# A change to a kernel

A Trainium2 kernel in raw Bass. Each change is traced through the code before it is run; then its result is given, and at the end why.

## The inputs

From the reference program:

~~~python
kernel_name = 'mk_seq_preln_d1_jaxref_r4_f75eec'
_drawn_inputs = setup_inputs
def setup_inputs(seed: int=0):
    np.random.seed(seed)
    _w = jnp.asarray
    def _L0_attn_setup():
        import jax, jax.numpy as jnp
        import numpy as np
        D_IN = 256
        D_OUT = 256
        key = jax.random.key(seed)
        kx, kq, kk, kv = jax.random.split(key, 4)
        x = jax.random.normal(kx, (4, 512, D_IN), dtype=jnp.float32)
        s = 1.0 / np.sqrt(D_IN)
        Wq = jax.random.uniform(kq, (D_IN, D_OUT), jnp.float32, -s, s)
        Wk = jax.random.uniform(kk, (D_IN, D_OUT), jnp.float32, -s, s)
        Wv = jax.random.uniform(kv, (D_IN, D_OUT), jnp.float32, -s, s)
        return {'x': x, 'Wq': Wq, 'Wk': Wk, 'Wv': Wv}
    _L0_attn_in = _L0_attn_setup()
    def _L0_ffn_setup():
        import jax, jax.numpy as jnp
        import numpy as np
        B, S, H = (2, 512, 256)
        E_ROUTED = 8
        TOP_K = 2
        I = 512
        key = jax.random.key(seed)
        ks = jax.random.split(key, 9)
        s = 0.02
        return {'x': jax.random.normal(ks[0], (B, S, H), dtype=jnp.float32), 'shared_gate': jax.random.normal(ks[1], (I, H), dtype=jnp.float32) * s, 'shared_up': jax.random.normal(ks[2], (I, H), dtype=jnp.float32) * s, 'shared_down': jax.random.normal(ks[3], (H, I), dtype=jnp.float32) * s, 'gate_w': jax.random.normal(ks[4], (E_ROUTED, H, I), dtype=jnp.float32) * s, 'up_w': jax.random.normal(ks[5], (E_ROUTED, H, I), dtype=jnp.float32) * s, 'down_w': jax.random.normal(ks[6], (E_ROUTED, I, H), dtype=jnp.float32) * s, 'router_w': jax.random.normal(ks[7], (E_ROUTED, H), dtype=jnp.float32) * s, 'routing_bias': jnp.zeros((E_ROUTED,), dtype=jnp.float32)}
    _L0_ffn_in = _L0_ffn_setup()
    _d = {'L0_attn_x': _L0_attn_in['x'], 'L0_attn_Wq': _L0_attn_in['Wq'], 'L0_attn_Wk': _L0_attn_in['Wk'], 'L0_attn_Wv': _L0_attn_in['Wv'], 'L0_ffn_shared_gate': _L0_ffn_in['shared_gate'], 'L0_ffn_shared_up': _L0_ffn_in['shared_up'], 'L0_ffn_shared_down': _L0_ffn_in['shared_down'], 'L0_ffn_gate_w': _L0_ffn_in['gate_w'], 'L0_ffn_up_w': _L0_ffn_in['up_w'], 'L0_ffn_down_w': _L0_ffn_in['down_w'], 'L0_ffn_router_w': _L0_ffn_in['router_w'], 'L0_ffn_routing_bias': _L0_ffn_in['routing_bias']}
    _x0 = _d['L0_attn_x']
    _d['L0_attn_x'] = jax.random.normal(jax.random.fold_in(jax.random.key(seed), 1), (8, 512, 256), dtype=_x0.dtype)
    del _x0
    return _d
def setup_inputs(seed=0):
    import zlib
    import numpy as np
    out = dict(_drawn_inputs(seed))
    spreads = {'L0_ffn_routing_bias': (0.0, 0.8)}
    factors = {'L0_ffn_gate_w': 3.398,
     'L0_ffn_up_w': 3.355,
     'L0_ffn_down_w': 3.355,
     'L0_ffn_router_w': 3.923,
     'L0_ffn_shared_gate': 2.858,
     'L0_ffn_shared_up': 2.692,
     'L0_ffn_shared_down': 2.703}
    for name, (base, spread) in spreads.items():
        noise = np.random.default_rng([zlib.crc32(name.encode()), seed]).standard_normal(out[name].shape)
        drawn = base * np.exp(spread * noise) if base else spread * noise
        out[name] = jnp.asarray(drawn.astype(out[name].dtype))
    for name, factor in factors.items():
        out[name] = (out[name] * factor).astype(out[name].dtype)
    return out
~~~

## The kernel

This version passes the check below. Parts that the changes do not touch are left out, as marked.

~~~python
from contextlib import ExitStack
import concourse.bass as bass
from concourse import mybir
F32 = mybir.dt.float32
F16 = mybir.dt.float16
BF16 = mybir.dt.bfloat16
I32 = mybir.dt.int32
ALU = mybir.AluOpType
ACT = mybir.ActivationFunctionType
X = mybir.AxisListType.X
ds = bass.ds
P = 128
B, S, D = 8, 512, 256
T = B * S
E, TOPK, I = 8, 2, 512
NB = S // P
KD = D // P
KI = I // P
NP = NB * (NB + 1) // 2
TT = 256
BLOCKS = (TOPK * T - E) // P + E
PAIRS = (TOPK * T // P - E) // 2
SINGLES = BLOCKS - 2 * PAIRS
TILES = PAIRS + (SINGLES + 1) // 2
TAB = PAIRS + SINGLES
EPS = 1e-5
WS = 16.0
NEG = -1e30
FAR = float(1 << 20)
MAT = KD * I
WJ = 3 * MAT
CH = WJ // 4
CHUNKS = 4
REG = T + P
SPARE = E * REG
ROWS = (E + 1) * REG
RW = 2 * D + 2 * (1 + E)
RC = RW // 2
SHARED = T // TT
assert PAIRS % 2 == 0 and TILES % 2 == 0 and SINGLES % 2 == 1
def wait(eng, sem, value):
    if isinstance(value, int) and value <= 0:
        return
    eng.wait_ge(sem, value)
def gate(eng, sem, value, passed):
    if isinstance(value, int) and value <= 0:
        return
    eng.wait_ge(sem, value)
    eng.sem_inc(passed, 1)
class Chain:
    def __init__(self, eng, sem, per, run):
        self.eng, self.sem, self.per, self.run, self.k = eng, sem, per, run, 0
    def then(self, ins):
        ins.then_inc(self.sem, 1)
        self.k += 1
        assert self.k <= self.per
        return ins
    def last(self):
        self.eng.wait_ge(self.sem, self.run * self.per + self.k)
def build(nc, x, wq_t, wk_t, wv, w_all, router, bias, out):
    with ExitStack() as ctx:
        ctx.enter_context(nc.allow_low_precision(reason="sums of whole numbers below 2^24, written as int32"))
        def sb(name, width, dt):
            return ctx.enter_context(nc.sbuf_tensor(name, [P, width], dt))
        def sem(name):
            return ctx.enter_context(nc.semaphore(name))
        rows = nc.dram_tensor("rows", [ROWS, RC], I32, kind="Internal").ap()
# ... lines 68 to 73 left out
        xn32 = sb("xn32", NB * D, F32)
# ... lines 75 to 83 left out
        th = sb("th", 2 * 2 * TT, F32)
# ... lines 85 to 122 left out
        aux = sb("aux", 2 * 2 * (1 + E), I32)
        start_tab = sb("start_tab", TAB + 2, I32)
        w_tab = sb("w_tab", TAB + 2, I32)
        ti = sb("ti", 2 * E, I32)
        tneg = sb("tneg", TAB, F32)
        xt = xn2t
        ysb = p32
        tabs = phl[:, :].bitcast(F32)
        tio, oh, ot = (tabs[:, i * PAIRS * E:(i + 1) * PAIRS * E] for i in range(3))
        tf = tabs[:, 3 * PAIRS * E:3 * PAIRS * E + 10 * E]
        tsum = tabs[:, 3 * PAIRS * E + 10 * E:3 * PAIRS * E + 10 * E + 2 * PAIRS]
        bank = [ctx.enter_context(nc.psum_tensor(f"bank{i}", [P, 512], F32)) for i in range(8)]
        G, U, Y = [bank[0], bank[2]], [bank[1], bank[3]], bank[4]
        PT0, PT1, PT2 = bank[5], bank[6], bank[7]
        T_BANK, V_BANK, S_BANK, PV_BANK = (PT0, PT1), (PT2, U[1]), (G[1], PT0, PT1, PT2), (PT1, PT2)
        PX_BANK = PT0
# ... lines 139 to 180 left out
        gu_mm = sem("gu_mm")
        f_tanh, f_sg, f_h, f_hi, f_lo = sem("f_tanh"), sem("f_sg"), sem("f_h"), sem("f_hi"), sem("f_lo")
        dn_mm = sem("dn_mm")
        y_read = sem("y_read")
        xt_in = [sem("xt_in0"), sem("xt_in1")]
        ax_in = [sem("ax_in0"), sem("ax_in1")]
        y_out = sem("y_out")
        out_done = sem("out_done")
        sp_past, pool_past, dve_past, act_past = (sem(f"{n}_past") for n in ("sp", "pool", "dve", "act"))
        R_STEPS = 13
        LN1_STEPS, LN2_STEPS = 7, 6
        T_STEPS, T2_STEPS = 19, 16
        ZERO_ROWS, ROWS_PER = 16, TOPK * NB * 16
        R_MASK = 7
        AX_LAST = 8 * PAIRS + 16 * (TILES - 2 - PAIRS)
        AW = 2 * (1 + E)
        def at(q):
            return q * (q + 1) // 2
        P32_AT, PHL_AT = (0, P, 4 * P, 0), (0, 8 * P, 2 * P, 8 * P)
        def blk(t3):
            return t3.rearrange("p (n d) -> p n d", n=NB)
        def w_ap(j, part, off, n):
            return w[:, ds(j * (2 * WJ) + (part * WJ + off), n)]
        PASSES = ((0, 0), (0, 1), (1, 0))
        block = ctx.enter_context(nc.Block())
        @block.sync
        def _(sp):
# ... lines 208 to 218 left out
            def w_load(chunk, slot):
                gate(sp, w_lo, chunk - 1, sp_past)
                sp.dma_start(wst[:, slot * CH:(slot + 1) * CH],
                             w_all[:, ds(chunk * CH, CH)]).then_inc(w_in[slot], 16)
            w_load(0, 0)
            w_load(1, 1)
            def x_load(b, done):
                sp.dma_start(blk(x1[:, b * NB * D:(b + 1) * NB * D]),
                             x[b * S:(b + 1) * S, :].rearrange("(n p) d -> p n d", p=P)).then_inc(done, 16)
            x_load(1, x_second)
            def xn_transpose(b):
                gate(sp, s_mm, NB * b, sp_past)
                gate(sp, xn_lo, b + 1, sp_past)
                sp.dma_start_transpose(xnt[:, :].rearrange("p (n r) -> p n r", r=P),
                                       xnrow[:, :]).then_inc(xnt_in, 16)
# ... lines 234 to 238 left out
            def out_base(b):
                gate(sp, y_read, 2 * b + 2, sp_past)
                sp.dma_start(out[ds(b * S, S), :].rearrange("(n p) d -> p n d", p=P),
                             blk(x1[:, ds(b * (NB * D), NB * D)])).then_inc(out_done, 16)
# ... lines 243 to 288 left out
            def free_rows(read):
                gate(sp, gu_mm, read, sp_past)
            def free_aux(used):
                gate(sp, y_out, used, sp_past)
            def load_tile(n, slot, read, used):
                row = sp.value_load(start_tab[0:1, ds(n, 1)], min_val=0, max_val=ROWS - TT)
                free_rows(read)
                sp.dma_start_transpose(
                    xt[:, slot * 4 * TT:(slot + 1) * 4 * TT].rearrange("p (c r) -> p c r", r=TT),
                    rows[ds(row, TT), 0:D].bitcast(F16)).then_inc(xt_in[slot], 16)
                free_aux(used)
                sp.dma_start(aux[:, slot * AW:(slot + 1) * AW].rearrange("p (a c) -> p a c", a=2),
                             rows[ds(row, TT), D:RC].rearrange("(a p) c -> p a c", p=P)
                             ).then_inc(ax_in[slot], 16)
            def load_blocks(n, slot, entry, blocks=2):
                found = [sp.value_load(start_tab[0:1, ds(entry + a, 1)], min_val=0, max_val=ROWS - P)
                         for a in range(blocks)]
                free_rows(n * 2 + (2 * SHARED - 2))
                for a, row in enumerate(found):
                    sp.dma_start_transpose(
                        xt[:, (slot * 2 + a) * 4 * P:(slot * 2 + a + 1) * 4 * P].rearrange("p (c r) -> p c r", r=P),
                        rows[ds(row, P), 0:D].bitcast(F16)).then_inc(xt_in[slot], 16)
                free_aux(n * 32 - 32)
                for a, row in enumerate(found):
                    sp.dma_start(aux[:, (slot * 2 + a) * (1 + E):(slot * 2 + a + 1) * (1 + E)],
                                 rows[ds(row, P), D:RC]).then_inc(ax_in[slot], 16)
            sp.wait_ge(tab, T_STEPS)
            sp.wait_ge(rows_in, ZERO_ROWS + B * ROWS_PER)
            load_tile(0, 0, 2 * SHARED - 4, 0)
# ... lines 318 to 320 left out
                for s in range(2):
                    load_tile(n + s, s, n * 2 + (2 * SHARED - 2 + 2 * s), n * 32 - (32 - 32 * s))
            sp.wait_ge(tab2, T2_STEPS)
            with sp.Fori(PAIRS, TILES - 2, 2) as n:
                for s in range(2):
                    load_blocks(n + s, s, n * 2 + (2 * s - PAIRS))
            load_blocks(TILES - 2, 0, TAB - 3)
            load_blocks(TILES - 1, 1, TAB - 1, blocks=1)
            sp.wait_ge(y_out, 32 * TILES - 16)
        @block.gpsimd
        def _(pool):
            cc = nc.gpsimd
            steps = [0]
            def const(ins):
                ins.then_inc(c_rdy, 1)
                steps[0] += 1
            def const_wait():
                pool.wait_ge(c_rdy, steps[0])
            const(cc.iota(tokidx[:, :], pattern=[[P, B * NB]], base=0, channel_multiplier=1))
            pool.wait_ge(c_dve, 1)
            cc.iota(xrow[0][:, 0:RW].bitcast(I32)[:, D:D + 1], pattern=[[0, 1]], base=T,
                    channel_multiplier=1).then_inc(c_pad, 1)
# ... lines 343 to 361 left out
            def rstd_of(i, lns, steps, run, rdy):
                pool.wait_ge(lns, run * steps + 6)
                cc.tensor_tensor(rstd[i][:, :], ve[i][:, :], halves[:, :], ALU.pow).then_inc(rdy, 1)
            def xn_low(b):
                pool.wait_ge(xn_hi, b + 1)
                cc.tensor_tensor(xnrow[:, :].rearrange("p (n c) -> p n c", n=NB)[:, :, D:2 * D], blk(xn32[:, :]),
                                 xnrow[:, :].rearrange("p (n c) -> p n c", n=NB)[:, :, 0:D],
                                 ALU.subtract).then_inc(xn_lo, 1)
            def w_low(g, slot, j, c):
                gate(pool, w_hi, g + 1, pool_past)
                cc.tensor_tensor(w[:, ds(j * (2 * WJ) + (WJ + c * CH), CH)], wst[:, slot * CH:(slot + 1) * CH],
                                 w[:, ds(j * (2 * WJ) + c * CH, CH)], ALU.subtract).then_inc(w_lo, 1)
            def put_idx(b, par):
                if par == 0:
                    pool.wait_ge(rows_in, ZERO_ROWS)
                cc.tensor_copy(xrow[par][:, :].bitcast(I32).rearrange("p (n c) -> p n c", n=NB)[:, :, D],
                               tokidx[:, ds(b * NB, NB)]).then_inc(idx_put, 1)
            def scatter(b, par, k):
                gate(pool, sidx_rdy, b + 1, pool_past)
                gate(pool, xrow_in, b * 16 + 16, pool_past)
                gate(pool, idx_put, b + 1, pool_past)
                for n in range(NB):
                    cc.indirect_dma_start(
                        rows, bass.IndirectOffsetOnAxis(ap=sidx[:, k * NB + n:k * NB + n + 1], axis=0),
                        xrow[par][:, n * RW:(n + 1) * RW].bitcast(I32), None).then_inc(rows_in, 16)
# ... lines 387 to 422 left out
            for q in range(NB):
                pool.wait_ge(pt_in[q], 16 * B)
            cc.iota(tio.rearrange("p (t e) -> p t e", t=PAIRS), pattern=[[1, PAIRS], [0, E]],
                    base=0, channel_multiplier=0, **imp).then_inc(tio_rdy, 1)
            put_idx(B - 1, (B - 1) % 2)
            for k in range(TOPK):
                scatter(B - 1, (B - 1) % 2, k)
            def y_add(n, slot, cnt, single=False, blocks=2):
                gate(pool, y_read, n + (SHARED + 1), pool_past)
                gate(pool, ax_in[slot], cnt, pool_past)
                for a in range(blocks):
                    if a == 0 or single:
                        gate(pool, y_out, n * 32 + 16 * a, pool_past)
                    cc.indirect_dma_start(
                        out, bass.IndirectOffsetOnAxis(
                            ap=aux[:, slot * AW + a * (1 + E):slot * AW + a * (1 + E) + 1], axis=0),
                        ysb[:, (slot * 2 + a) * D:(slot * 2 + a + 1) * D], None,
                        compute_op=ALU.add).then_inc(y_out, 16)
            pool.wait_ge(out_done, 16 * B)
            pool.wait_ge(dump_in, 16)
            y_add(0, 0, 16)
            with pool.Fori(1, PAIRS - 1, 2) as n:
                for s in range(2):
                    y_add(n + s, (1 + s) % 2, n * 8 + (8 + 16 * s))
            y_add(PAIRS - 1, 1, 8 * PAIRS)
            with pool.Fori(PAIRS, TILES - 2, 2) as n:
                for s in range(2):
                    y_add(n + s, s, n * 16 + (32 - 8 * PAIRS), single=True)
            y_add(TILES - 2, 0, AX_LAST + 32, single=True)
            y_add(TILES - 1, 1, AX_LAST + 16, blocks=1)
        @block.scalar
        def _(act):
            a = nc.scalar
            def copy(o, i, scale=1.0):
                return a.activation(o, i, ACT.Copy, scale=scale)
            def w_split(g, slot, cnt, j, c):
                piece = wst[:, slot * CH:(slot + 1) * CH]
                act.wait_ge(w_in[slot], cnt)
                copy(piece, piece, WS).then_inc(w_scaled, 1)
                gate(act, w_scaled, g + 1, act_past)
                copy(w[:, ds(j * (2 * WJ) + c * CH, CH)], piece).then_inc(w_hi, 1)
            def xn_normalise(b):
                gate(act, ln1, b * LN1_STEPS + LN1_STEPS, act_past)
# ... lines 466 to 473 left out
            def xn_high(b):
                act.wait_ge(xn_put, b + 1)
                if isinstance(b, int) and b < 2:
                    wait(act, xnt_in, 16 * b)
                else:
                    gate(act, xn2t_in, 32 * b - 32, act_past)
                    act.wait_ge(xrow_in, 16 * b - 16)
                copy(xnrow[:, :].rearrange("p (n c) -> p n c", n=NB)[:, :, 0:D], blk(xn32[:, :])).then_inc(xn_hi, 1)
# ... lines 482 to 491 left out
            def ffn_half(t, half, inline=False):
                tanh(t, half, inline)
                split_h(t, half, inline)
            def tanh(t, half, inline=False):
                act.wait_ge(gu_mm, t * 2 + half + 1)
                if not inline:
                    act.wait_ge(f_lo, t * 2 - 2 + half + 1)
                a.activation(th[:, half * 512:(half + 1) * 512], G[half][:, :], ACT.Tanh,
                             scale=0.5 / WS).then_inc(f_tanh, 1)
            def split_h(t, half, inline=False):
                act.wait_ge(f_h, t * 2 + half + 1)
                if not inline:
                    act.wait_ge(dn_mm, t * 2 - 2 + half + 1)
                copy(h[:, half * 512:(half + 1) * 512], th[:, half * 512:(half + 1) * 512]).then_inc(f_hi, 1)
            def xn2_high(b, par, h2):
                if h2 == 0:
                    act.wait_ge(xnt_in, 16 * B if isinstance(b, int) and b == B - 1 else 16 * b + 32)
                act.wait_ge(xn2_put, NB * b + 2 * h2 + 2)
                copy(xnrow[:, :].rearrange("p (n c) -> p n c", n=NB)[:, 2 * h2:2 * h2 + 2, 0:D],
                     blk(xn32[:, :])[:, 2 * h2:2 * h2 + 2]).then_inc(xn2_hi, 1)
# ... lines 512 to 580 left out
            act.wait_ge(lg_read, B)
            a.activation(ez[:, :], z[:, :], ACT.Exp, scale=-1.0).then_inc(r_exp, 1)
            for t in (SHARED - 2, SHARED - 1):
                for half in range(2):
                    ffn_half(t, half)
            def y_copy(n, slot, cnt, free, single=False, blocks=2):
                entries = [n * 2 + (a - PAIRS) for a in range(blocks)] if single else [n]
                found = [act.value_load(w_tab[0:1, ds(i, 1)], min_val=0, max_val=E) for i in entries]
                gate(act, ax_in[slot], cnt, act_past)
                gate(act, y_out, free, act_past)
                gate(act, dn_mm, n * 2 + (2 * SHARED + blocks), act_past)
                for c in range(blocks):
                    j = found[c if single else 0]
                    ins = a.activation(ysb[:, (slot * 2 + c) * D:(slot * 2 + c + 1) * D], Y[:, c * D:(c + 1) * D],
                                       ACT.Copy, scale=aux[:, :].bitcast(F32)[
                                           :, ds(j + (slot * AW + c * (1 + E)), 1)])
                ins.then_inc(y_read, 1)
            def tile(n, before=None, single=False, halves_=2):
                ffn_half(n + SHARED, 0)
                if before is not None:
                    y_copy(n - 1, *before, single=single)
                if halves_ == 2:
                    ffn_half(n + SHARED, 1)
            act.wait_ge(tab, T_STEPS)
            tile(0)
            tile(1, (0, 16, 0))
            tile(2, (1, 16, 0))
            with act.Fori(3, PAIRS - 1, 2) as n:
                for s in range(2):
                    tile(n + s, (s, n * 8 + 8, n * 32 - (64 - 32 * s)))
            for n in (PAIRS - 1, PAIRS):
                tile(n, ((n - 1) % 2, 16 * ((n - 1) // 2 + 1), 32 * (n - 2)))
            act.wait_ge(tab2, T2_STEPS)
            with act.Fori(PAIRS + 1, TILES - 1, 2) as n:
                for s in range(2):
                    tile(n + s, (s, n * 16 + (16 - 8 * PAIRS), n * 32 - (64 - 32 * s)), single=True)
            n = TILES - 1
            tile(n, (0, AX_LAST + 32, 32 * (n - 2)), single=True, halves_=1)
            y_copy(n, 1, AX_LAST + 16, 32 * (n - 1), single=True, blocks=1)
        @block.vector
        def _(dve):
            d = nc.vector
# ... lines 623 to 625 left out
            d.memset(cumh[:, :], 0.0).then_inc(c_dve, 1)
            def low(o, full, hi, scale=None):
                if scale is None:
                    return d.tensor_tensor(o, full, hi, ALU.subtract)
                return d.scalar_tensor_tensor(out=o, in0=full, scalar=scale, in1=hi, op0=ALU.mult, op1=ALU.subtract)
            def stats_of(i, lns, steps, run, src, chain=None):
                c = Chain(dve, lns, steps, run)
                for n in range(NB):
                    ins = d.bn_stats(stats[:, 6 * n:6 * n + 6], src(n))
                c.then(ins)
                aggregate(i, c)
                return c
            def aggregate(i, c):
                gate(dve, c.sem, c.run * c.per + 1, dve_past)
                for n in range(NB):
                    c.then(d.bn_aggr(mv[i][:, 2 * n:2 * n + 2], stats[:, 6 * n:6 * n + 6]))
                c.last()
                c.then(d.tensor_scalar(ve[i][:, :], mv[i][:, :].rearrange("p (n c) -> p n c", c=2)[:, :, 1],
                                       EPS, None, ALU.add))
            def shift_of(run, c):
                dve.wait_ge(rstd1_rdy, run + 1)
                c.then(d.scalar_tensor_tensor(out=nmr[:, :], in0=mv[0][:, :].rearrange("p (n c) -> p n c", c=2)[:, :, 0],
                                              scalar=-1.0, in1=rstd[0][:, :], op0=ALU.mult, op1=ALU.mult))
            def x_of(b):
                return lambda i: x1[:, ds(b * (NB * D) + i * D, D)]
# ... lines 651 to 671 left out
            def read_logits(r, o=Y):
                dve.wait_ge(lg_mm, r + 1)
                d.scalar_tensor_tensor(out=z[:, :], in0=o[:, 0:NB * E], scalar=1.0 / WS, in1=biases[:, :],
                                       op0=ALU.mult, op1=ALU.add).then_inc(lg_read, 1)
# ... lines 676 to 689 left out
            def one_hots(r, c):
                c.then(d.tensor_copy(idxf[:, :].rearrange("p (k n) -> p k n", k=TOPK),
                                     ix8[:, :].rearrange("p (n e) -> p e n", e=E)[:, 0:TOPK, :])); c.last()
                c.then(d.tensor_tensor(b3(one_hot), eidx[:, :].unsqueeze(1).to_broadcast([P, TOPK * NB, E]),
                                       idxf[:, :].unsqueeze(2).to_broadcast([P, TOPK * NB, E]), ALU.is_equal)); c.last()
                c.then(d.tensor_tensor(mask[:, :], one_hot[:, 0:NB * E], one_hot[:, NB * E:2 * NB * E], ALU.add))
                assert c.k == R_MASK
# ... lines 697 to 711 left out
            def places(r):
                dve.wait_ge(px_mm, r + 1)
                d.tensor_tensor(pos[:, :], PX_BANK[:, 0:NB * E], base[:, :], ALU.add).then_inc(px_dve, 1)
                d.tensor_copy(cumh[:, :], cum[:, :]).then_inc(px_dve, 1)
            def row_numbers(r):
# ... lines 717 to 721 left out
                dve.wait_ge(rows_in, ROWS_PER * r + ZERO_ROWS)
                d.tensor_reduce(sidx[:, :], b3(pm), X, ALU.add).then_inc(sidx_rdy, 1)
            def ffn_half(t, half):
                g, u = G[half], U[half]
                tb = th[:, half * 512:(half + 1) * 512]
                dve.wait_ge(f_tanh, t * 2 + half + 1)
                d.scalar_tensor_tensor(out=tb, in0=tb, scalar=1.0, in1=g[:, :], op0=ALU.add,
                                       op1=ALU.mult).then_inc(f_sg, 1)
                dve.wait_ge(f_sg, t * 2 + half + 1)
                d.scalar_tensor_tensor(out=tb, in0=tb, scalar=0.5 / (WS * WS), in1=u[:, :], op0=ALU.mult,
                                       op1=ALU.mult).then_inc(f_h, 1)
            def ffn_low(t, half):
                tb = th[:, half * 512:(half + 1) * 512]
                dve.wait_ge(f_hi, t * 2 + half + 1)
                low(h[:, (2 + half) * 512:(3 + half) * 512], tb, h[:, half * 512:(half + 1) * 512]).then_inc(f_lo, 1)
            def add_shared(t, blk0):
                dve.wait_ge(dn_mm, t * 2 + 2)
                o = x1[:, ds(blk0 * D, 2 * D)]
                d.scalar_tensor_tensor(out=o, in0=Y[:, :], scalar=1.0 / WS, in1=o, op0=ALU.mult,
                                       op1=ALU.add).then_inc(y_read, 1)
            def ln2_put(b, h2):
                if h2 == 0:
                    dve.wait_ge(xn_lo, b + 2 if not isinstance(b, int) or b < B - 1 else B)
                    dve.wait_ge(rstd2_rdy, b + 1)
                for i in (2 * h2, 2 * h2 + 1):
                    d.tensor_scalar(xn32[:, i * D:(i + 1) * D], x_of(b)(i), mv[1][:, 2 * i:2 * i + 1],
                                    rstd[1][:, i:i + 1], ALU.subtract, ALU.mult).then_inc(xn2_put, 1)
            def ln2_low(b, par, h2):
                dve.wait_ge(xn2_hi, 2 * b + h2 + 1)
                r0 = xnrow[:, :].rearrange("p (n c) -> p n c", n=NB)[:, 2 * h2:2 * h2 + 2]
                low(r0[:, :, D:2 * D], blk(xn32[:, :])[:, 2 * h2:2 * h2 + 2], r0[:, :, 0:D]).then_inc(xn2_lo, 1)
# ... lines 753 to 763 left out
                def p_low(q):
                    n = (q + 1) * P
                    dve.wait_ge(p_hi, NB * b + q + 1)
                    low(phl[:, PHL_AT[q] + n:PHL_AT[q] + 2 * n], p32[:, P32_AT[q]:P32_AT[q] + n],
                        phl[:, PHL_AT[q]:PHL_AT[q] + n]).then_inc(p_lo, 1)
# ... lines 769 to 810 left out
                def second_products():
                    ffn_low(tb, 0)
                    add_shared(ta, b * NB - NB)
                    ffn_low(tb, 1)
# ... lines 815 to 846 left out
            CF, INC, PREV, VAL, TMP, ONE, STEP, NBL, BASE, USED = (r_(i) for i in range(10))
            CNT = PT2[0:1, 0:E]
# ... lines 849 to 897 left out
            table_of_singles()
            def tile(n, shared_before=False):
                t = n + SHARED
                ffn_half(t, 0)
                if shared_before:
                    add_shared(SHARED - 1, T // P - 2)
                ffn_low(t, 0)
                ffn_half(t, 1)
                ffn_low(t, 1)
            tile(0, True)
            with dve.Fori(1, TILES - 1) as n:
                tile(n)
            ffn_half(SHARED + TILES - 1, 0)
            ffn_low(SHARED + TILES - 1, 0)
        @block.tensor
        def _(pe):
            mm = nc.tensor.matmul
# ... lines 915 to 924 left out
            def gate_up(t, half, j, moving, shape3, covered=False):
                if not covered:
                    pe.wait_ge(f_h, t * 2 - 2 + half + 1)
                for m, o in enumerate((G[half], U[half])):
                    for i in range(2):
                        dst = o[:, i * TT:(i + 1) * TT]
                        if shape3:
                            dst = dst.rearrange("p (n r) -> p n r", r=P)
                        cnt = 0
                        for k in range(KD):
                            for ws, ms in PASSES:
                                ins = mm(dst, w_ap(j, ws, m * MAT + k * I + (2 * half + i) * P, P),
                                         moving(ms * KD + k), start=(cnt == 0), stop=(cnt == 3 * KD - 1))
                                cnt += 1
                ins.then_inc(gu_mm, 1)
            def down(t, j, covered=False):
                if not covered:
                    pe.wait_ge(y_read, t)
                cnt = 0
                for half in range(2):
                    pe.wait_ge(f_lo, t * 2 + half + 1)
                    for i in (2 * half, 2 * half + 1):
                        for hs, ws in PASSES:
                            for a in range(2):
                                ins = mm(Y[:, a * D:(a + 1) * D],
                                         h[:, (hs * KI + i) * TT + a * P:(hs * KI + i) * TT + (a + 1) * P],
                                         w_ap(j, ws, 2 * MAT + i * D, D), start=(cnt == 0),
                                         stop=(cnt == 6 * KI - 1), skip_group_check=True)
                                cnt += 1
                    ins.then_inc(dn_mm, 1)
# ... lines 955 to 991 left out
            def half_batch(src4, i):
                return lambda c: src4[:, 2 * i:2 * i + 2, c, :]
# ... lines 994 to 1061 left out
            pe.wait_ge(px_dve, 3 * B)
            mm(PT2[:, 0:E], ones[:, :], cumh[:, :], start=True, stop=True).then_inc(cnt_mm, 1)
            gate_up(tb, 0, 0, half_batch(xn4, 1), True)
            down(ta, 0)
            gate_up(tb, 1, 0, half_batch(xn4, 1), True)
            def expert(entry):
                return pe.value_load(w_tab[0:1, ds(entry, 1)], min_val=0, max_val=E)
            def block_gate_up(t, a, j, slot):
                pe.wait_ge(f_h, t * 2 - 2 + a + 1)
                for m, o in enumerate((G[a], U[a])):
                    for i in range(KI):
                        cnt = 0
                        for k in range(KD):
                            for ws, ms in PASSES:
                                c = (slot * 2 + a) * 4 + ms * KD + k
                                ins = mm(o[:, i * P:(i + 1) * P], w_ap(j, ws, m * MAT + k * I + i * P, P),
                                         xt[:, c * P:(c + 1) * P], start=(cnt == 0), stop=(cnt == 3 * KD - 1))
                                cnt += 1
                ins.then_inc(gu_mm, 1)
            def block_down(t, js):
                pe.wait_ge(y_read, t)
                for a, j in enumerate(js):
                    pe.wait_ge(f_lo, t * 2 + a + 1)
                    cnt = 0
                    for i in range(KI):
                        for hs, ws in PASSES:
                            ins = mm(Y[:, a * D:(a + 1) * D],
                                     h[:, (2 * hs + a) * 2 * TT + i * P:(2 * hs + a) * 2 * TT + (i + 1) * P],
                                     w_ap(j, ws, 2 * MAT + i * D, D), start=(cnt == 0),
                                     stop=(cnt == 3 * KI - 1))
                            cnt += 1
                    ins.then_inc(dn_mm, 1)
            def tile(n, slot, cnt, j, j_before):
                t = n + SHARED
                moving = lambda c: xt[:, (slot * 4 + c) * TT:(slot * 4 + c + 1) * TT]
                pe.wait_ge(xt_in[slot], cnt)
                gate_up(t, 0, j, moving, False)
                down(t - 1, expert(n - 1) if j_before is None else j_before)
                gate_up(t, 1, j, moving, False)
            def block_tile(n, slot, cnt, blocks=2, after_pair=False):
                t = n + SHARED
                entry = n * 2 - PAIRS
                pe.wait_ge(xt_in[slot], cnt)
                block_gate_up(t, 0, expert(entry), slot)
                if after_pair:
                    down(t - 1, expert(PAIRS - 1))
                else:
                    block_down(t - 1, [expert(entry - 2), expert(entry - 1)])
                if blocks == 2:
                    block_gate_up(t, 1, expert(entry + 1), slot)
            pe.wait_ge(tab, T_STEPS)
            pe.wait_ge(w_lo, (E + 1) * CHUNKS)
            tile(0, 0, 16, expert(0), 0)
# ... lines 1115 to 1118 left out
                tile(n + 1, 0, n * 8 + 24, j_next, j)
            tile(PAIRS - 1, 1, 8 * PAIRS, expert(PAIRS - 1), None)
            pe.wait_ge(tab2, T2_STEPS)
            block_tile(PAIRS, 0, 8 * PAIRS + 32, after_pair=True)
            with pe.Fori(PAIRS + 1, TILES - 1, 2) as n:
                block_tile(n, 1, n * 16 + (16 - 8 * PAIRS))
                block_tile(n + 1, 0, n * 16 + (48 - 8 * PAIRS))
            block_tile(TILES - 1, 1, AX_LAST + 16, blocks=1)
            block_down(SHARED + TILES - 1, [expert(TAB - 1)])
def kernel(**inputs):
    import numpy as np
    import concourse.bacc as bacc
    from concourse.bass_utils import run_bass_kernel_spmd
    g = lambda n: np.asarray(inputs[n])
    nc = bacc.Bacc("TRN2", target_bir_lowering=False, num_devices=1)
    def up(a):
        return a.reshape(KD, P, I).transpose(1, 0, 2).reshape(P, KD * I)
    def down(a):
        return a.reshape(KI, P, D).transpose(1, 0, 2).reshape(P, KI * D)
    cols = [up(g("L0_ffn_shared_gate").T), up(g("L0_ffn_shared_up").T), down(g("L0_ffn_shared_down").T)]
    for e in range(E):
        cols += [up(g("L0_ffn_gate_w")[e]), up(g("L0_ffn_up_w")[e]), down(g("L0_ffn_down_w")[e])]
    arrays = {
        "x": np.ascontiguousarray(g("L0_attn_x").reshape(T, D)),
        "wq_t": np.ascontiguousarray(g("L0_attn_Wq").T),
        "wk_t": np.ascontiguousarray(g("L0_attn_Wk").T),
        "wv": np.ascontiguousarray(g("L0_attn_Wv")),
        "w_all": np.ascontiguousarray(np.concatenate(cols, axis=1)),
        "router": np.ascontiguousarray(g("L0_ffn_router_w").T),
        "bias": np.ascontiguousarray(g("L0_ffn_routing_bias")),
    }
    aps = {n: nc.dram_tensor(n, a.shape, F32, kind="ExternalInput").ap() for n, a in arrays.items()}
    out = nc.dram_tensor("out", (T + P, D), F32, kind="ExternalOutput").ap()
    build(nc, **aps, out=out)
    r = run_bass_kernel_spmd(nc, [arrays], core_ids=[0])
    return r.results[0]["out"][:T].reshape(B, S, D)
~~~

## The check

Each version is built for the chip and then run in the instruction-level simulator with its race detector on. The run must end, and the outputs must be finite and agree with the reference within bounds. A version can fail by a data race, a semaphore race, a deadlock, NaN or inf, wrong values, a read of memory that it has not written, or a refusal by the build. The simulator fills memory that was never written with NaN and refuses most reads of bytes that still belong to an earlier tile.

## Change 1, to the kernel above

~~~diff
--- before.py
+++ after.py
@@ -21,7 +21,6 @@
 BLOCKS = (TOPK * T - E) // P + E
 PAIRS = (TOPK * T // P - E) // 2
 SINGLES = BLOCKS - 2 * PAIRS
-TILES = PAIRS + (SINGLES + 1) // 2
 TAB = PAIRS + SINGLES
 EPS = 1e-5
 WS = 16.0
@@ -37,7 +36,8 @@
 RW = 2 * D + 2 * (1 + E)
 RC = RW // 2
 SHARED = T // TT
-assert PAIRS % 2 == 0 and TILES % 2 == 0 and SINGLES % 2 == 1
+FFN0 = SHARED + PAIRS
+assert PAIRS % 2 == 0 and SINGLES % 2 == 1
 def wait(eng, sem, value):
     if isinstance(value, int) and value <= 0:
         return
@@ -126,12 +126,15 @@
         ti = sb("ti", 2 * E, I32)
         tneg = sb("tneg", TAB, F32)
         xt = xn2t
+        aux_b = xn32
+        ht = v
         ysb = p32
         tabs = phl[:, :].bitcast(F32)
         tio, oh, ot = (tabs[:, i * PAIRS * E:(i + 1) * PAIRS * E] for i in range(3))
         tf = tabs[:, 3 * PAIRS * E:3 * PAIRS * E + 10 * E]
         tsum = tabs[:, 3 * PAIRS * E + 10 * E:3 * PAIRS * E + 10 * E + 2 * PAIRS]
         bank = [ctx.enter_context(nc.psum_tensor(f"bank{i}", [P, 512], F32)) for i in range(8)]
+        YB = (bank[4], bank[5])
         G, U, Y = [bank[0], bank[2]], [bank[1], bank[3]], bank[4]
         PT0, PT1, PT2 = bank[5], bank[6], bank[7]
         T_BANK, V_BANK, S_BANK, PV_BANK = (PT0, PT1), (PT2, U[1]), (G[1], PT0, PT1, PT2), (PT1, PT2)
@@ -184,6 +187,8 @@
         y_read = sem("y_read")
         xt_in = [sem("xt_in0"), sem("xt_in1")]
         ax_in = [sem("ax_in0"), sem("ax_in1")]
+        aux_b_in, now_put = sem("aux_b_in"), sem("now_put")
+        ht_in = [sem("ht_in0"), sem("ht_in1")]
         y_out = sem("y_out")
         out_done = sem("out_done")
         sp_past, pool_past, dve_past, act_past = (sem(f"{n}_past") for n in ("sp", "pool", "dve", "act"))
@@ -192,7 +197,6 @@
         T_STEPS, T2_STEPS = 19, 16
         ZERO_ROWS, ROWS_PER = 16, TOPK * NB * 16
         R_MASK = 7
-        AX_LAST = 8 * PAIRS + 16 * (TILES - 2 - PAIRS)
         AW = 2 * (1 + E)
         def at(q):
             return q * (q + 1) // 2
@@ -300,18 +304,23 @@
                 sp.dma_start(aux[:, slot * AW:(slot + 1) * AW].rearrange("p (a c) -> p a c", a=2),
                              rows[ds(row, TT), D:RC].rearrange("(a p) c -> p a c", p=P)
                              ).then_inc(ax_in[slot], 16)
-            def load_blocks(n, slot, entry, blocks=2):
-                found = [sp.value_load(start_tab[0:1, ds(entry + a, 1)], min_val=0, max_val=ROWS - P)
-                         for a in range(blocks)]
-                free_rows(n * 2 + (2 * SHARED - 2))
-                for a, row in enumerate(found):
-                    sp.dma_start_transpose(
-                        xt[:, (slot * 2 + a) * 4 * P:(slot * 2 + a + 1) * 4 * P].rearrange("p (c r) -> p c r", r=P),
-                        rows[ds(row, P), 0:D].bitcast(F16)).then_inc(xt_in[slot], 16)
-                free_aux(n * 32 - 32)
-                for a, row in enumerate(found):
-                    sp.dma_start(aux[:, (slot * 2 + a) * (1 + E):(slot * 2 + a + 1) * (1 + E)],
-                                 rows[ds(row, P), D:RC]).then_inc(ax_in[slot], 16)
+            def load_block(b, slot):
+                row = sp.value_load(start_tab[0:1, ds(b + PAIRS, 1)], min_val=0, max_val=ROWS - P)
+                free_rows(b + (2 * FFN0 - 1))
+                sp.dma_start_transpose(
+                    xt[:, slot * 4 * TT:slot * 4 * TT + 4 * P].rearrange("p (c r) -> p c r", r=P),
+                    rows[ds(row, P), 0:D].bitcast(F16)).then_inc(xt_in[slot], 16)
+            def load_aux(b):
+                row = sp.value_load(start_tab[0:1, ds(b + PAIRS, 1)], min_val=0, max_val=ROWS - P)
+                sp.dma_start(aux_b[:, ds(b * (1 + E), 1 + E)],
+                             rows[ds(row, P), D:RC].bitcast(F32)).then_inc(aux_b_in, 16)
+            def h_transpose(b, slot):
+                if not isinstance(b, int) or b > 1:
+                    gate(sp, dn_mm, b + (2 * FFN0 - 1), sp_past)
+                gate(sp, f_lo, b + (2 * FFN0 + 1), sp_past)
+                sp.dma_start_transpose(
+                    ht[:, slot * 8 * P:(slot + 1) * 8 * P].rearrange("p (c r) -> p c r", r=P),
+                    h[:, slot * 4 * TT:(slot + 1) * 4 * TT]).then_inc(ht_in[slot], 16)
             sp.wait_ge(tab, T_STEPS)
             sp.wait_ge(rows_in, ZERO_ROWS + B * ROWS_PER)
             load_tile(0, 0, 2 * SHARED - 4, 0)
@@ -321,12 +330,21 @@
                 for s in range(2):
                     load_tile(n + s, s, n * 2 + (2 * SHARED - 2 + 2 * s), n * 32 - (32 - 32 * s))
             sp.wait_ge(tab2, T2_STEPS)
-            with sp.Fori(PAIRS, TILES - 2, 2) as n:
+            load_block(0, 0)
+            load_block(1, 1)
+            with sp.Fori(0, SINGLES) as b:
+                load_aux(b)
+            for b in range(2):
+                load_block(b + 2, b)
+                h_transpose(b, b)
+            with sp.Fori(2, SINGLES - 3, 2) as b:
                 for s in range(2):
-                    load_blocks(n + s, s, n * 2 + (2 * s - PAIRS))
-            load_blocks(TILES - 2, 0, TAB - 3)
-            load_blocks(TILES - 1, 1, TAB - 1, blocks=1)
-            sp.wait_ge(y_out, 32 * TILES - 16)
+                    load_block(b + (2 + s), s)
+                    h_transpose(b + s, s)
+            load_block(SINGLES - 1, 0)
+            for b in range(SINGLES - 3, SINGLES):
+                h_transpose(b, b % 2)
+            sp.wait_ge(y_out, 32 * PAIRS + 16 * SINGLES)
         @block.gpsimd
         def _(pool):
             cc = nc.gpsimd
@@ -427,17 +445,25 @@
             put_idx(B - 1, (B - 1) % 2)
             for k in range(TOPK):
                 scatter(B - 1, (B - 1) % 2, k)
-            def y_add(n, slot, cnt, single=False, blocks=2):
+            def y_add(n, slot, cnt):
                 gate(pool, y_read, n + (SHARED + 1), pool_past)
                 gate(pool, ax_in[slot], cnt, pool_past)
-                for a in range(blocks):
-                    if a == 0 or single:
-                        gate(pool, y_out, n * 32 + 16 * a, pool_past)
+                gate(pool, y_out, n * 32, pool_past)
+                for a in range(2):
                     cc.indirect_dma_start(
                         out, bass.IndirectOffsetOnAxis(
                             ap=aux[:, slot * AW + a * (1 + E):slot * AW + a * (1 + E) + 1], axis=0),
                         ysb[:, (slot * 2 + a) * D:(slot * 2 + a + 1) * D], None,
                         compute_op=ALU.add).then_inc(y_out, 16)
+            def y_add_block(b, slot):
+                now = aux[:, slot * AW:slot * AW + 1]
+                cc.tensor_copy(now, aux_b[:, :].bitcast(I32)[:, ds(b * (1 + E), 1)]).then_inc(now_put, 1)
+                gate(pool, now_put, b + 1, pool_past)
+                gate(pool, y_read, b + (FFN0 + 1), pool_past)
+                gate(pool, y_out, b * 16 + 32 * PAIRS, pool_past)
+                cc.indirect_dma_start(
+                    out, bass.IndirectOffsetOnAxis(ap=now, axis=0),
+                    ysb[:, slot * 2 * D:(slot * 2 + 1) * D], None, compute_op=ALU.add).then_inc(y_out, 16)
             pool.wait_ge(out_done, 16 * B)
             pool.wait_ge(dump_in, 16)
             y_add(0, 0, 16)
@@ -445,11 +471,11 @@
                 for s in range(2):
                     y_add(n + s, (1 + s) % 2, n * 8 + (8 + 16 * s))
             y_add(PAIRS - 1, 1, 8 * PAIRS)
-            with pool.Fori(PAIRS, TILES - 2, 2) as n:
+            pool.wait_ge(aux_b_in, 16 * SINGLES)
+            with pool.Fori(0, SINGLES - 1, 2) as b:
                 for s in range(2):
-                    y_add(n + s, s, n * 16 + (32 - 8 * PAIRS), single=True)
-            y_add(TILES - 2, 0, AX_LAST + 32, single=True)
-            y_add(TILES - 1, 1, AX_LAST + 16, blocks=1)
+                    y_add_block(b + s, s)
+            y_add_block(SINGLES - 1, 0)
         @block.scalar
         def _(act):
             a = nc.scalar
@@ -583,24 +609,41 @@
             for t in (SHARED - 2, SHARED - 1):
                 for half in range(2):
                     ffn_half(t, half)
-            def y_copy(n, slot, cnt, free, single=False, blocks=2):
-                entries = [n * 2 + (a - PAIRS) for a in range(blocks)] if single else [n]
-                found = [act.value_load(w_tab[0:1, ds(i, 1)], min_val=0, max_val=E) for i in entries]
+            def y_copy(n, slot, cnt, free):
+                j = act.value_load(w_tab[0:1, ds(n, 1)], min_val=0, max_val=E)
                 gate(act, ax_in[slot], cnt, act_past)
                 gate(act, y_out, free, act_past)
-                gate(act, dn_mm, n * 2 + (2 * SHARED + blocks), act_past)
-                for c in range(blocks):
-                    j = found[c if single else 0]
+                gate(act, dn_mm, n * 2 + (2 * SHARED + 2), act_past)
+                for c in range(2):
                     ins = a.activation(ysb[:, (slot * 2 + c) * D:(slot * 2 + c + 1) * D], Y[:, c * D:(c + 1) * D],
                                        ACT.Copy, scale=aux[:, :].bitcast(F32)[
                                            :, ds(j + (slot * AW + c * (1 + E)), 1)])
                 ins.then_inc(y_read, 1)
-            def tile(n, before=None, single=False, halves_=2):
+            def tile(n, before=None):
                 ffn_half(n + SHARED, 0)
                 if before is not None:
-                    y_copy(n - 1, *before, single=single)
-                if halves_ == 2:
-                    ffn_half(n + SHARED, 1)
+                    y_copy(n - 1, *before)
+                ffn_half(n + SHARED, 1)
+            def block_h(b, slot):
+                act.wait_ge(gu_mm, b + (2 * FFN0 + 1))
+                act.wait_ge(f_lo, b + (2 * FFN0 - 1))
+                a.activation(th[:, slot * 512:(slot + 1) * 512], G[slot][:, :], ACT.Tanh,
+                             scale=0.5 / WS).then_inc(f_tanh, 1)
+                act.wait_ge(f_h, b + (2 * FFN0 + 1))
+                if isinstance(b, int) and b < 2:
+                    act.wait_ge(dn_mm, 2 * FFN0)
+                else:
+                    act.wait_ge(ht_in[slot], b * 8 - 8 * slot)
+                copy(h[:, slot * 1024:slot * 1024 + 512], th[:, slot * 512:(slot + 1) * 512]).then_inc(f_hi, 1)
+            def y_copy_block(b, slot):
+                j = act.value_load(w_tab[0:1, ds(b + PAIRS, 1)], min_val=0, max_val=E)
+                if isinstance(b, int) and b == 0:
+                    gate(act, y_out, 32 * (PAIRS - 1), act_past)
+                else:
+                    gate(act, y_out, b * 16 + (32 * PAIRS - 16), act_past)
+                gate(act, dn_mm, b + (2 * FFN0 + 1), act_past)
+                a.activation(ysb[:, slot * 2 * D:(slot * 2 + 1) * D], YB[slot][:, 0:D], ACT.Copy,
+                             scale=aux_b[:, ds(j + b * (1 + E), 1)]).then_inc(y_read, 1)
             act.wait_ge(tab, T_STEPS)
             tile(0)
             tile(1, (0, 16, 0))
@@ -608,15 +651,20 @@
             with act.Fori(3, PAIRS - 1, 2) as n:
                 for s in range(2):
                     tile(n + s, (s, n * 8 + 8, n * 32 - (64 - 32 * s)))
-            for n in (PAIRS - 1, PAIRS):
-                tile(n, ((n - 1) % 2, 16 * ((n - 1) // 2 + 1), 32 * (n - 2)))
+            n = PAIRS - 1
+            tile(n, ((n - 1) % 2, 16 * ((n - 1) // 2 + 1), 32 * (n - 2)))
             act.wait_ge(tab2, T2_STEPS)
-            with act.Fori(PAIRS + 1, TILES - 1, 2) as n:
+            y_copy(n, 1, 8 * PAIRS, 32 * (n - 1))
+            block_h(0, 0)
+            block_h(1, 1)
+            act.wait_ge(aux_b_in, 16 * SINGLES)
+            with act.Fori(2, SINGLES - 1, 2) as b:
                 for s in range(2):
-                    tile(n + s, (s, n * 16 + (16 - 8 * PAIRS), n * 32 - (64 - 32 * s)), single=True)
-            n = TILES - 1
-            tile(n, (0, AX_LAST + 32, 32 * (n - 2)), single=True, halves_=1)
-            y_copy(n, 1, AX_LAST + 16, 32 * (n - 1), single=True, blocks=1)
+                    block_h(b + s, s)
+                    y_copy_block(b + (s - 2), s)
+            block_h(SINGLES - 1, 0)
+            for b in range(SINGLES - 3, SINGLES):
+                y_copy_block(b, b % 2)
         @block.vector
         def _(dve):
             d = nc.vector
@@ -722,14 +770,17 @@
                 dve.wait_ge(rows_in, ROWS_PER * r + ZERO_ROWS)
                 d.tensor_reduce(sidx[:, :], b3(pm), X, ALU.add).then_inc(sidx_rdy, 1)
             def ffn_half(t, half):
+                h_of(t * 2 + half + 1, half)
+            def h_of(count, half):
                 g, u = G[half], U[half]
                 tb = th[:, half * 512:(half + 1) * 512]
-                dve.wait_ge(f_tanh, t * 2 + half + 1)
+                dve.wait_ge(f_tanh, count)
                 d.scalar_tensor_tensor(out=tb, in0=tb, scalar=1.0, in1=g[:, :], op0=ALU.add,
                                        op1=ALU.mult).then_inc(f_sg, 1)
-                dve.wait_ge(f_sg, t * 2 + half + 1)
+                dve.wait_ge(f_sg, count)
                 d.scalar_tensor_tensor(out=tb, in0=tb, scalar=0.5 / (WS * WS), in1=u[:, :], op0=ALU.mult,
                                        op1=ALU.mult).then_inc(f_h, 1)
+                return tb
             def ffn_low(t, half):
                 tb = th[:, half * 512:(half + 1) * 512]
                 dve.wait_ge(f_hi, t * 2 + half + 1)
@@ -905,10 +956,18 @@
                 ffn_half(t, 1)
                 ffn_low(t, 1)
             tile(0, True)
-            with dve.Fori(1, TILES - 1) as n:
+            with dve.Fori(1, PAIRS) as n:
                 tile(n)
-            ffn_half(SHARED + TILES - 1, 0)
-            ffn_low(SHARED + TILES - 1, 0)
+            def block_h(b, slot):
+                i = b + (2 * FFN0 + 1)
+                tb = h_of(i, slot)
+                dve.wait_ge(f_hi, i)
+                low(h[:, slot * 1024 + 512:(slot + 1) * 1024], tb,
+                    h[:, slot * 1024:slot * 1024 + 512]).then_inc(f_lo, 1)
+            with dve.Fori(0, SINGLES - 1, 2) as b:
+                for s in range(2):
+                    block_h(b + s, s)
+            block_h(SINGLES - 1, 0)
         @block.tensor
         def _(pe):
             mm = nc.tensor.matmul
@@ -1066,31 +1125,31 @@
             gate_up(tb, 1, 0, half_batch(xn4, 1), True)
             def expert(entry):
                 return pe.value_load(w_tab[0:1, ds(entry, 1)], min_val=0, max_val=E)
-            def block_gate_up(t, a, j, slot):
-                pe.wait_ge(f_h, t * 2 - 2 + a + 1)
-                for m, o in enumerate((G[a], U[a])):
-                    for i in range(KI):
-                        cnt = 0
-                        for k in range(KD):
-                            for ws, ms in PASSES:
-                                c = (slot * 2 + a) * 4 + ms * KD + k
-                                ins = mm(o[:, i * P:(i + 1) * P], w_ap(j, ws, m * MAT + k * I + i * P, P),
-                                         xt[:, c * P:(c + 1) * P], start=(cnt == 0), stop=(cnt == 3 * KD - 1))
-                                cnt += 1
+            def block_gate_up(b, slot):
+                j = expert(b + PAIRS)
+                pe.wait_ge(xt_in[slot], b * 8 + (8 * PAIRS + 16 - 8 * slot))
+                pe.wait_ge(f_h, b + (2 * FFN0 - 1))
+                for m, o in enumerate((G[slot], U[slot])):
+                    cnt = 0
+                    for k in range(KD):
+                        for xs, ws in PASSES:
+                            c = slot * 8 + xs * KD + k
+                            ins = mm(o[:, :], xt[:, c * P:(c + 1) * P], w_ap(j, ws, m * MAT + k * I, I),
+                                     start=(cnt == 0), stop=(cnt == 3 * KD - 1))
+                            cnt += 1
                 ins.then_inc(gu_mm, 1)
-            def block_down(t, js):
-                pe.wait_ge(y_read, t)
-                for a, j in enumerate(js):
-                    pe.wait_ge(f_lo, t * 2 + a + 1)
-                    cnt = 0
-                    for i in range(KI):
-                        for hs, ws in PASSES:
-                            ins = mm(Y[:, a * D:(a + 1) * D],
-                                     h[:, (2 * hs + a) * 2 * TT + i * P:(2 * hs + a) * 2 * TT + (i + 1) * P],
-                                     w_ap(j, ws, 2 * MAT + i * D, D), start=(cnt == 0),
-                                     stop=(cnt == 3 * KI - 1))
-                            cnt += 1
-                    ins.then_inc(dn_mm, 1)
+            def block_down(b, slot):
+                j = expert(b + PAIRS)
+                pe.wait_ge(ht_in[slot], b * 8 + (16 - 8 * slot))
+                pe.wait_ge(y_read, FFN0 if isinstance(b, int) and b == 0 else b + (FFN0 - 1))
+                cnt = 0
+                for i in range(KI):
+                    for hs, ws in PASSES:
+                        c = slot * 8 + hs * KI + i
+                        ins = mm(YB[slot][:, 0:D], ht[:, c * P:(c + 1) * P], w_ap(j, ws, 2 * MAT + i * D, D),
+                                 start=(cnt == 0), stop=(cnt == 3 * KI - 1))
+                        cnt += 1
+                ins.then_inc(dn_mm, 1)
             def tile(n, slot, cnt, j, j_before):
                 t = n + SHARED
                 moving = lambda c: xt[:, (slot * 4 + c) * TT:(slot * 4 + c + 1) * TT]
@@ -1098,17 +1157,6 @@
                 gate_up(t, 0, j, moving, False)
                 down(t - 1, expert(n - 1) if j_before is None else j_before)
                 gate_up(t, 1, j, moving, False)
-            def block_tile(n, slot, cnt, blocks=2, after_pair=False):
-                t = n + SHARED
-                entry = n * 2 - PAIRS
-                pe.wait_ge(xt_in[slot], cnt)
-                block_gate_up(t, 0, expert(entry), slot)
-                if after_pair:
-                    down(t - 1, expert(PAIRS - 1))
-                else:
-                    block_down(t - 1, [expert(entry - 2), expert(entry - 1)])
-                if blocks == 2:
-                    block_gate_up(t, 1, expert(entry + 1), slot)
             pe.wait_ge(tab, T_STEPS)
             pe.wait_ge(w_lo, (E + 1) * CHUNKS)
             tile(0, 0, 16, expert(0), 0)
@@ -1119,12 +1167,16 @@
                 tile(n + 1, 0, n * 8 + 24, j_next, j)
             tile(PAIRS - 1, 1, 8 * PAIRS, expert(PAIRS - 1), None)
             pe.wait_ge(tab2, T2_STEPS)
-            block_tile(PAIRS, 0, 8 * PAIRS + 32, after_pair=True)
-            with pe.Fori(PAIRS + 1, TILES - 1, 2) as n:
-                block_tile(n, 1, n * 16 + (16 - 8 * PAIRS))
-                block_tile(n + 1, 0, n * 16 + (48 - 8 * PAIRS))
-            block_tile(TILES - 1, 1, AX_LAST + 16, blocks=1)
-            block_down(SHARED + TILES - 1, [expert(TAB - 1)])
+            block_gate_up(0, 0)
+            down(FFN0 - 1, expert(PAIRS - 1))
+            block_gate_up(1, 1)
+            with pe.Fori(2, SINGLES - 1, 2) as b:
+                for s in range(2):
+                    block_gate_up(b + s, s)
+                    block_down(b + (s - 2), s)
+            block_gate_up(SINGLES - 1, 0)
+            for b in range(SINGLES - 3, SINGLES):
+                block_down(b, b % 2)
 def kernel(**inputs):
     import numpy as np
     import concourse.bacc as bacc
~~~

### Trace

1. Hunks in order.
 - Constants: `TILES` is removed and `FFN0 = SHARED + PAIRS` added. T=4096, so BLOCKS=71, PAIRS=28, SINGLES=15, TAB=43, SHARED=16, FFN0=44.
 - Names: `aux_b = xn32`, `ht = v`, `YB = (bank[4], bank[5])`; new semaphores `aux_b_in`, `now_put`, `ht_in[0..1]`.
 - SP: `load_block`, `load_aux`, `h_transpose` replace `load_blocks`; final wait on `y_out` 1136.
 - Pool: `y_add` for pairs only; `y_add_block` for singles.
 - ACT: pair-only `y_copy`; `block_h` and `y_copy_block`; y_copy(27) moves before the blocks.
 - DVE: `h_of` and `block_h`.
 - PE: tokens become the stationary operand in `block_gate_up`; `block_down` reads `ht`.

2. xt slots. `free_rows(b + (2 * FFN0 - 1))` waits for gu_mm b+87. b=0: 87, and tile 26, the last user of slot 0, ended at 86. b=1: 88, tile 27. b=2: 89, block 0. b=14: 101, block 12. The PE wait on `xt_in` is `b*8 + 240 - 8*slot`: 240, 240, 256, and 352 for b=14. Each slot had 14 tiles, 224, plus 16 per block. These agree.

3. Operand shapes. A block has four chunks of 128 at `slot*1024`; `c = slot*8 + xs*KD + k` finds them. The stationary operand is [128,128], the moving operand 512 columns of w, the output one 2 KiB bank with one accumulation group. The Trainium skill (PSUM page) allows up to 512 fp32 columns per matmul, so this is legal. Y uses 256 columns of one bank, again one group.

4. G, U, th. PE waits f_h b+87: b=0 needs tile 27 half 0 (87), b=2 needs block 0 (89). ACT waits f_lo b+87 before it rewrites th; same arithmetic. DVE counts are b+89 for f_tanh, f_sg, f_hi. All exact.

5. h. Block 0 puts hi in 0:512 and lo in 512:1024, on top of pair data. `act.wait_ge(dn_mm, 2 * FFN0)` is 88, after both halves of down(43). For b=2 the wait is `ht_in[0]` 16, b=3 `ht_in[1]` 16, b=14 `ht_in[0]` 112: transpose b-2 each time. The SP read follows f_lo b+89, which follows f_hi through DVE. Closed.

6. ht over v. The transpose needs 2048 two-byte columns; the declaration of v is left out, so its width and dtype stay open. Rewrites wait dn_mm b+87: b=2 wants 89, block_down(0). PE waits `ht_in`: 16, 16, 32. The 2-byte, 128-partition, SBUF destination and a single SP stream fit the DMA rules.

7. aux_b over xn32: 15*9=135 of 1024 columns. The last readers of xn32 precede the final scatter, and SP has waited for `rows_in` in full. Readers wait `aux_b_in` 240, the total. Scale index b*9+j is in range. Closed.

8. Pool `now`. Column 0 of aux slot 0 was last read by y_add(26), complete at y_out 864, which y_add(27) gated. Slot 1 is rewritten after y_add_block(0) gated 896. b=2 follows the gate 912. The copy is followed by `gate(pool, now_put, b + 1, ...)`. Fine.

9. Does block_down(0) see the special wait? `FFN0 if isinstance(b, int) and b == 0 else b + (FFN0 - 1)`: it is called as `block_down(b + (s - 2), s)` inside `pe.Fori(2, SINGLES - 1, 2)`, where b is a run-time value, not an int. The only integer calls are 12, 13, 14. So the branch is dead and block 0 waits y_read 43, not 44. Bank 4 is still read by y_copy(27). However, the same PE instruction group waits `ht_in[0]` 16, behind f_lo 89, behind f_hi 89, and ACT issues that copy after y_copy(27); ACT is strict FIFO, and `ins.then_inc(y_read, 1)` on the second of two activations already relies on a later increment covering the earlier one. The bank is ordered by that chain.

10. The same dead branch stands in ACT: `if isinstance(b, int) and b == 0: gate(act, y_out, 32 * (PAIRS - 1), ...)`, i.e. 864. The call is `y_copy_block(b + (s - 2), s)` in `act.Fori(2, SINGLES - 1, 2)`. First trip, s=0: the else branch, 0*16 + 896 - 16 = 880. Next, block 1: 896; block 2: 912.
 What increments `y_out` around 880? y_add(27) gates 864, then issues two scatter-add DMAs, a=0 and a=1, with no wait between them; each adds 16. They take the count from 864 to 896. So 880 lies midway, with both in flight.

11. Can something order the two? y_add has only `gate(pool, y_out, n * 32, ...)` before its loop. The Trainium skill's DMA page says DMAs are not ordered by sharing a queue, and that engine completions of two DMAs on one semaphore can fill a count between them. Hence 880 can be met by a=0, by a=1, or by a mix. Does ACT already know 896 by another route? Its earlier y_out wait is `32 * (n - 1)` = 864 for y_copy(27), and the dn_mm, ht_in, f_lo and aux_b_in waits do not pass through y_add(27). Pool waits 896 only in y_add_block(0), after y_read 45, which this very y_copy produces. So the wait is ambiguous.
 The data it guards, ysb slot 0, was released at 864, so bytes are safe; the ambiguity is in the semaphore alone. All pair-region waits elsewhere are multiples of 32.

12. Deadlock. SP: load 2 (gu 89), transpose 0, load 3 (gu 90), transpose 1, then load 4 (gu 91), transpose 2 (dn 89). PE: gate_up 0, down(43), gate_up 1, gate_up 2, down 0. Each need is issued earlier. The SP loop ends at b=10, loads reach 13, then load 14 and transposes 12 to 14. The final `y_out` 896+240=1136 is reached.

13. ysb for later blocks: y_out 16b+880 means y_add_block(b-2), and Pool serialises singles by its own gate, so only b=0 is ambiguous. Bank 5's earlier routing reader is covered by `px_dve` 3*B.

14. Weighing. Values and addresses agree in the printed lines, apart from v's hidden declaration. The one fault is the wait for 880 on `y_out`, meetable by either of two unordered DMAs; it stands on every schedule because the integer branch can never be taken there. The forecast is a semaphore race at the first y_copy_block, with some chance that the detector treats the two scatters as ordered.

Verdict before the run: it fails with a semaphore race (chance of passing: 30 in 100).

### Result

The version failed with a semaphore race.

~~~text
SemaphoreRace: Activation (I-2281) waits for semaphore $179 y_out >= 880, which can be met by Pool (I-1222) (incremented it to 848), Pool (I-1225) (incremented it to 864), Pool (I-1236) (incremented it to 880) and also by Pool (I-1222) (incremented it to 848), Pool (I-1225) (incremented it to 864), Pool (I-1239) (incremented it to 896): on hardware the wait may pass after either.
~~~

## Trying a fix

Steps 10 and 11 found this fault. Activation (I-2281) is `y_copy_block` for block 0, waiting for 880; Pool (I-1236) and (I-1239) are the unordered scatters of `y_add(27)`. Peeling the first loop trip makes the integer branch reachable, giving 864. PE has step 9's same dead branch, so it is peeled too.

~~~diff
--- before.py
+++ after.py
@@ -659,5 +659,8 @@
             block_h(1, 1)
             act.wait_ge(aux_b_in, 16 * SINGLES)
-            with act.Fori(2, SINGLES - 1, 2) as b:
+            for b in range(2, 4):
+                block_h(b, b % 2)
+                y_copy_block(b - 2, b % 2)
+            with act.Fori(4, SINGLES - 1, 2) as b:
                 for s in range(2):
                     block_h(b + s, s)
@@ -1171,5 +1174,8 @@
             down(FFN0 - 1, expert(PAIRS - 1))
             block_gate_up(1, 1)
-            with pe.Fori(2, SINGLES - 1, 2) as b:
+            for b in range(2, 4):
+                block_gate_up(b, b % 2)
+                block_down(b - 2, b % 2)
+            with pe.Fori(4, SINGLES - 1, 2) as b:
                 for s in range(2):
                     block_gate_up(b + s, s)
~~~

Block 0 now waits for 864, which frees `ysb` slot 0, and both scatters of `y_add(27)` are gated behind that count. Block 1 keeps 896 and block 2 keeps 912. PE waits for `y_read` 44, which `y_copy(27)` supplies before block 0 needs it, so no cycle arises. The loops run 4 to 13 in five trips. A later fault hidden by the first, or wrong values, remains the main risk. Chance of passing: 82 in 100.

The patched version passed the check.

The run confirms that the peeled trips pass the check; the patched version was not run on a chip. The patch cures the fault: block 0 waits for 864, the count that Pool itself passed before either scatter of tile 27. It gives up only the compactness of the two loops. The PE hunk was not tested alone; step 9's chain already ordered bank 4, so its need is not proven. No other printed place needs mending.

## Why change 1 failed

An increment that a wait does not count is safe if it is ordered after the wait or after the increments that the wait counted. Each of tile 27's scatters is ordered after neither when the other one makes up the count. The Trainium skill's DMA page agrees that DMAs sharing a semaphore can fill each other's counts. Before the change, every `free` count of `y_copy` was a multiple of 32, so it always fell after both scatters of a tile.

On a chip the code settles that the wait is harmless: 880 cannot arrive before Pool has passed 864, when slot 0 of `ysb` is already free, and tile 27's DMAs read slot 1. Only the checker objects.

The trace in hindsight. The forecast was right, and steps 10 and 11 decided it. Step 11 is false in "earlier y_out wait is `32 * (n - 1)` = 864 for y_copy(27)": n is 27, so it is 832. The conclusion survives, since neither 832 nor 864 orders the two scatters. Its "only" is loose too: `y_add` also gates `y_read` and `ax_in` before the loop, but neither gate stands between the two scatters. Step 9's other dead branch, y_read 43 instead of 44, closed through the ACT chain; the patched version waits 44 there, and the message names no fault in it. Step 6 left the declaration of `v` open, and the patched version, which keeps `ht = v`, settles that for the check. Steps 7 and 13 rested partly on left-out lines about earlier readers of `xn32` and bank 5.

To carry over. When a helper chooses its first wait with `isinstance(b, int)`, check whether the first trip is called with a Python integer or a loop register. Then test whether the fallback count falls midway between two DMA increments, with neither ordered after the other nor after the wait.
